# A change to a kernel

A Trainium2 kernel in raw Bass. Each change is traced through the code before it is run; then its result is given, and at the end why.

## The inputs

From the reference program:

~~~python
kernel_name = 'mk_gnn_resnorm_d4_gnn_r32_65c6c1'
~~~

The reference program's inputs, by name, type and shape:

~~~text
x: float32 [3125, 128]
src: int32 [53125]
dst: int32 [53125]
edge_attr_9: float32 [53125, 9]
edge_weight: float32 [53125]
L0_gnn_W_in: float32 [128, 128]
L0_gnn_b_in: float32 [128]
L0_gnn_Wq: float32 [128, 128]
L0_gnn_bq: float32 [128]
L0_gnn_Wk: float32 [128, 128]
L0_gnn_bk: float32 [128]
L0_gnn_Wv: float32 [128, 128]
L0_gnn_bv: float32 [128]
L2_gnn_W: float32 [128, 128]
L2_gnn_att_src: float32 [4, 32]
L2_gnn_att_dst: float32 [4, 32]
L2_gnn_bias: float32 [128]
L2_gnn_gamma: float32 [128]
L2_gnn_beta: float32 [128]
L3_gnn_w0: float32 [32, 1, 32]
L3_gnn_w1: float32 [32, 1, 32]
L3_gnn_w2: float32 [32, 1, 32]
L3_gnn_w3: float32 [32, 1, 32]
L3_gnn_w4: float32 [32, 1, 32]
~~~

## The kernel

This version passes the check below. Parts that the changes do not touch are left out, as marked.

~~~python
import numpy as np
import concourse.bass as bass
from concourse import mybir
from contextlib import ExitStack
F32 = mybir.dt.float32
I32 = mybir.dt.int32
ALU = mybir.AluOpType
ACT = mybir.ActivationFunctionType
AX = mybir.AxisListType.X
P = 128
N = 3125
E = 53125
D = 128
G = 4
GE = G * P
NG = 2 * -(-E // (2 * GE))
EP = NG * GE
TN = -(-N // P)
NC = TN * P
TW = TN + 1
NP = TW * P
PAD_DST = NC - 1
# ... lines 23 to 37 stand in the diff
        size = int(np.prod(shape[1:]))
        bank = self.stack.enter_context(self.nc.psum_tensor(f"{self.name}_{name}", [P, -(-size // 512) * 512], F32))
        dims = " ".join(f"d{k}" for k in range(1, len(shape)))
# ... lines 41 to 47 stand in the diff
    shape = list(ap.shape)
    return ap.unsqueeze(axis).to_broadcast(shape[:axis] + [n] + shape[axis:])
def prepare(nc, d, c):
    with Stage(nc, "prep") as s:
        zeros = s.sb("zeros", [P, NC])
        cur = s.sb("cur", [P, EP // P], I32)
        prv = s.sb("prv", [P, EP // P], I32)
        src = s.sb("src", [P, EP // P], I32)
        brk = s.sb("brk", [P, EP // P])
        key = s.sb("key", [P, EP // P])
        end = s.sb("end", [1, 1])
        iota_i = s.sb("iota_i", [P, P], I32)
        pid_i = s.sb("pid_i", [P, 1], I32)
        loaded, zeroed, made, iotas, ones, moved, brk_ready, key_ready, stored = (
            s.sem(n) for n in ("loaded", "zeroed", "made", "iotas", "ones", "moved", "brk_ready", "key_ready",
# ... lines 63 to 65 left out
        def _(sp):
            sp.dma_start(cur[:], d.dst[1:EP + 1].rearrange("(p c) -> p c", p=P)).then_inc(loaded, 16)
            sp.dma_start(prv[:], d.dst[0:EP].rearrange("(p c) -> p c", p=P)).then_inc(loaded, 16)
            sp.dma_start(src[:], d.src.rearrange("(p c) -> p c", p=P)).then_inc(loaded, 16)
            sp.dma_start(c.bases[:], d.bases).then_inc(loaded, 16)
# ... lines 71 to 75 left out
            sp.dma_start(d.A[TRASH:TRASH + P].rearrange("(p r) -> p r", p=P), zeros[:, 0:1]).then_inc(stored, 16)
            sp.dma_start(d.brk[EP:EP + 1].rearrange("(p r) -> p r", p=1), end[:]).then_inc(stored, 16)
            sp.wait_ge(brk_ready, 1)
            sp.dma_start(d.brk[0:EP].rearrange("(p c) -> p c", p=P), brk[:]).then_inc(stored, 16)
            sp.wait_ge(key_ready, 1)
            sp.dma_start(d.key.rearrange("(p c) -> p c", p=P), key[:]).then_inc(stored, 16)
            sp.wait_ge(loaded, 80)
            sp.wait_ge(stored, 16 * (TN + 4))
        @block.gpsimd
        def _(pool):
            nc.gpsimd.memset(c.ident[:], 1.0).then_inc(ones, 1)
            nc.gpsimd.memset(c.lower[:], 1.0).then_inc(ones, 1)
            nc.gpsimd.iota(iota_i[:], pattern=[[1, P]], base=0, channel_multiplier=0).then_inc(iotas, 1)
            nc.gpsimd.iota(pid_i[:], pattern=[[0, 1]], base=0, channel_multiplier=1).then_inc(iotas, 1)
            pool.wait_ge(ones, 2)
            nc.gpsimd.affine_select(out=c.ident[:], in_=c.ident[:], compare_op=ALU.is_equal, fill=0.0,
                                    base=0, pattern=[[-1, P]], channel_multiplier=1).then_inc(made, 1)
            nc.gpsimd.affine_select(out=c.lower[:], in_=c.lower[:], compare_op=ALU.is_gt, fill=0.0,
                                    base=0, pattern=[[-1, P]], channel_multiplier=1).then_inc(made, 1)
            pool.wait_ge(made, 2)
        @block.vector
        def _(dve):
            nc.vector.memset(zeros[:], 0.0).then_inc(zeroed, 1)
            nc.vector.memset(end[:], -MASK).then_inc(zeroed, 1)
            dve.wait_ge(iotas, 2)
            nc.vector.tensor_copy(c.iota[:], iota_i[:]).then_inc(moved, 1)
            nc.vector.tensor_copy(c.pid[:], pid_i[:]).then_inc(moved, 1)
            dve.wait_ge(loaded, 80)
            nc.vector.tensor_tensor(brk[:], prv[:], cur[:], ALU.subtract).then_inc(moved, 1)
            dve.wait_ge(moved, 3)
            nc.vector.tensor_scalar(c.trash[:], c.pid[:], float(TRASH), None, ALU.add).then_inc(moved, 1)
# ... lines 107 to 110 left out
def node_tables(nc, c, s, loads, fix, w_row, stores, hidden=None, b_row=None):
# ... lines 112 to 119 left out
    loaded, cleared, weights, chained, staged, transposed, xt_ready, hid, ht_ready, multiplied, rows_ready = (
        s.sem(n) for n in ("loaded", "cleared", "weights", "chained", "staged", "transposed", "xt_ready", "hid",
                           "ht_ready", "multiplied", "rows_ready"))
# ... lines 123 to 125 left out
    def _(sp):
# ... lines 127 to 138 left out
        count = [0]
# ... lines 140 to 162 left out
    def _(act):
# ... lines 164 to 172 left out
    def _(pe):
# ... lines 174 to 203 left out
def gat_tables(nc, d, c):
    H, HD = 4, 32
# ... lines 206 to 221 left out
TPW = D + 7 * U
def tensor_tables(nc, d, c):
    C0, C1 = (1 / 64) ** 0.5 / 10 ** 0.5, (3 / 96) ** 0.5 / 10 ** 0.5
    third = 3 ** -0.5
    scale = [C0, C1 * third, C1 * third, C0 * third, C1]
    with Stage(nc, "tpw") as s:
# ... lines 228 to 231 left out
        for i in range(3):
            comp = slice(U + i, P, 3)
            loads += [(v2[comp, i, :], d.w[2]), (sV[comp, 0, i, :], d.w[3]), (sV[comp, 1, i, :], d.w[4])]
        def clear(chain):
            chain(nc.vector.memset(w[:], 0.0))
            chain(nc.vector.memset(v2[:], 0.0))
        def finish(chain):
            chain(nc.vector.tensor_scalar(w[:, 0:U], w[:, 0:U], scale[0], None, ALU.mult))
            chain(nc.vector.tensor_scalar(w[:, U:D].rearrange("p (w i) -> p i w", i=3), v2[:], scale[2], None,
                                          ALU.mult))
            chain(nc.vector.tensor_scalar(sU, sU, scale[1], None, ALU.mult))
# ... lines 243 to 272 stand in the diff
        p_score = s.ps("p_score", [H, GE])
        p_top = s.ps("p_top", [P, G, H])
# ... lines 275 to 488 stand in the diff
        sq = s.sb("sq", [P, TN, D])
        stats = s.sb("stats", [P, 3, TN])
        rows = s.sb("rows", [P, 3, D])
        p_t = [s.ps(f"p_t{k}", [P, 4, P]) for k in range(7)]
        loaded, chained, quotient, flipped, asked, rooted, ended, stored = (
            s.sem(n) for n in ("loaded", "chained", "quotient", "flipped", "asked", "rooted", "ended", "stored"))
        block = s.block()
        quads = [(k, min(k + 4, TN)) for k in range(0, TN, 4)]
        x = c.x[:, 0:TN, :]
        yt, den = c.acc[:, 0, 0:NC], c.acc[:, 1, 0:NC]
        @block.sync
        def _(sp):
            if inner:
                for k in range(3):
                    sp.dma_start(rows[:, k, :], bc(inner[k], 0, P)).then_inc(loaded, 16)
# ... lines 504 to 511 left out
        def _(pe):
            pe.wait_ge(quotient, 1)
            for q, (a, z) in enumerate(quads):
                for t in range(a, z):
                    last = nc.tensor.transpose(p_t[q][:, t - a, :], c.acc[:, 0, t * P:(t + 1) * P], c.ident[:])
                last.then_inc(flipped, 1)
        @block.scalar
        def _(act):
# ... lines 520 to 524 left out
        def _(dve):
            count = [0]
            def chain(instruction):
                count[0] += 1
                instruction.then_inc(chained, 1)
                dve.wait_ge(chained, count[0])
            norms = [0]
            def layernorm():
# ... lines 533 to 538 left out
                nc.vector.tensor_scalar(var, var, 1.0 / D, EPS, ALU.mult, ALU.add).then_inc(asked, 1)
# ... lines 540 to 547 left out
            dve.sem_inc(quotient, 1)
            if inner:
                dve.wait_ge(loaded, 48)
            bias, gamma, beta = (bc(rows[:, k, :], 1, TN) for k in range(3))
            for q, (a, z) in enumerate(quads):
                dve.wait_ge(flipped, q + 1)
                other = bias[:, a:z, :] if inner else x[:, a:z, :]
                chain(nc.vector.tensor_tensor(y[:, a:z, :], p_t[q][:, 0:z - a, :], other, ALU.add))
            if inner:
                layernorm()
                chain(nc.vector.tensor_tensor(y[:], y[:], gamma, ALU.mult))
                chain(nc.vector.tensor_tensor(y[:], y[:], beta, ALU.add))
                chain(nc.vector.tensor_tensor(y[:], y[:], x, ALU.add))
            layernorm()
# ... lines 562 to 574 stand in the diff
        p_h = s.ps("p_h", [P, len(chunks) * CH])
        p_t = s.ps("p_t", [P, 4, P])
# ... lines 577 to 597 stand in the diff
        def _(pe):
            for q, (a, z) in enumerate(quads):
                if q:
                    pe.wait_ge(x01_ready, q)
                for t in range(a, z):
                    last = nc.tensor.transpose(p_t[:, t - a, :], c.x[:, t, :], c.ident[:])
                last.then_inc(x_flipped, 1)
            pe.wait_ge(h_ready, len(quads))
            pe.wait_ge(x01_ready, len(quads))
            pe.wait_ge(kept_in, 16 * KEEP)
# ... lines 608 to 614 stand in the diff
                        last = nc.tensor.matmul(p_h[:, a:z], h[:, k, :], rows[:, a:z], start=k == 0,
                                                stop=k == TN - 1)
                        if k == TN - 1:
                            last.then_inc(block_done, 1)
                    if KEEP <= k < TN - 1:
                        last.then_inc(used[slot], 1)
                    elif k == TN - 1:
                        pe.wait_ge(block_done, (i + 1) * len(chunks))
                        pe.sem_inc(used[slot], 1)
                for q, (a, z) in enumerate(quads):
                    pe.wait_ge(evacuated, i * len(chunks) + (z * P + CH - 1) // CH)
                    pe.wait_ge(h_ready, i * len(quads) + len(quads) + q)
                    for t in range(a, z):
                        last = nc.tensor.transpose(p_t[:, t - a, :], ht[:, t * P:(t + 1) * P], c.ident[:])
                    last.then_inc(flipped, 1)
                pe.wait_ge(h_ready, i * len(quads) + 2 * len(quads))
        @block.vector
        def _(dve):
            for q, (a, z) in enumerate(quads):
                dve.wait_ge(x_flipped, q + 1)
                nc.vector.tensor_scalar(x01[:, a * P:z * P], p_t[:, 0:z - a, :].rearrange("p t n -> p (t n)"),
                                        ALPHA, None, ALU.mult).then_inc(x01_ready, 1)
            with dve.Fori(0, STEPS) as i:
                for n, (a, z) in enumerate(chunks):
                    dve.wait_ge(block_done, i * len(chunks) + (n + 1))
                    nc.vector.scalar_tensor_tensor(ht[:, a:z], p_h[:, a:z], 1.0 - ALPHA, x01[:, a:z], ALU.mult,
                                                   ALU.add).then_inc(evacuated, 1)
        @block.scalar
        def _(act):
            for a, z in quads:
                nc.scalar.copy(h[:, a:z, :], c.x[:, a:z, :]).then_inc(h_ready, 1)
            with act.Fori(0, STEPS) as i:
                for q, (a, z) in enumerate(quads):
                    act.wait_ge(flipped, i * len(quads) + (q + 1))
                    nc.scalar.copy(h[:, a:z, :], p_t[:, 0:z - a, :]).then_inc(h_ready, 1)
def tensor_edges(nc, d, c):
    a, b6, c6 = 10 ** -0.5, 30 ** -0.5, 2 * 30 ** -0.5
    with Stage(nc, "tp") as s:
        two = range(2)
# ... lines 654 to 656 left out
        cols = [s.sb(f"cols{b}", [P, 4 * G], I32) for b in two]
        gat = [s.sb(f"gat{b}", [P, G, TPW]) for b in two]
        off = [s.sb(f"off{b}", [P, G]) for b in two]
        away = s.sb("away", [P, GE])
        pick = [s.sb(f"pick{b}", [P, G, P]) for b in two]
        msg = [s.sb(f"msg{b}", [P, G, 5, P]) for b in two]
        p_sum = [s.ps(f"p_sum{b}", [P, G, P]) for b in two]
        attr_in, passed, chained, offsets, awayed, picked, messages, summed, done = (
            s.sem(n) for n in ("attr_in", "passed", "chained", "offsets", "awayed", "picked", "messages", "summed",
                               "done"))
        ready = [s.sem(f"ready{b}") for b in two]
        gathered = [s.sem(f"gathered{b}") for b in two]
        block = s.block()
        @block.sync
        def _(sp):
# ... lines 672 to 678 left out
        def _(pool):
# ... lines 680 to 688 left out
        def _(act):
# ... lines 690 to 701 left out
        def _(dve):
# ... lines 703 to 718 left out
            with dve.Fori(0, NG // 2) as i:
# ... lines 720 to 741 left out
                for b in two:
                    g = i * 2 + b
                    dve.wait_ge(summed, g + 1)
                    for t in range(G):
                        base = dve.value_load(c.bases[0:1, bass.ds(g * G + t, 1)], min_val=0, max_val=NC - 1)
                        at = c.acc[:, 0, bass.ds(base, P)]
                        nc.vector.tensor_tensor(at, at, p_sum[b][:, t, :], ALU.add).then_inc(done, 1)
                        dve.wait_ge(done, g * G + (2 * G + t + 1))
        @block.tensor
        def _(pe):
            with pe.Fori(0, NG // 2) as i:
                for b in two:
                    g = i * 2 + b
                    pe.wait_ge(picked, g + 1)
                    pe.wait_ge(messages, (g + 1) * 6)
                    for t in range(G):
                        for k in range(5):
                            last = nc.tensor.matmul(p_sum[b][:, t, :], msg[b][:, t, k, :], pick[b][:, t, :],
                                                    start=k == 0, stop=k == 4)
                    last.then_inc(summed, 1)
# ... lines 762 to 764 left out
        self.src = args["src"]
        self.dst = args["dst"]
        self.bases = args["bases"]
        self.cols = args["cols"]
        self.wcol = args["wcol"]
# ... lines 770 to 781 left out
        self.bias = args["bias"]
# ... lines 783 to 787 left out
def build(nc, args, out, upto=12):
# ... lines 789 to 791 left out
    d.A = scratch("A", (NC * NC + P,))
    d.brk = scratch("brk", (EP + 1,))
    d.key = scratch("key", (EP,))
    d.q_rows = scratch("q_rows", (NP, D))
    d.kv_rows = scratch("kv_rows", (NP, 2 * D))
    d.xw_rows = scratch("xw_rows", (NP, D + 4))
    d.dst_rows = scratch("dst_rows", (NP, 4))
    d.tp_rows = scratch("tp_rows", (NP, TPW))
    with Stage(nc, "all") as s:
        c.x = s.sb("x", [P, TW, D])
        c.acc = s.sb("acc", [P, 2, NP])
        c.bases = s.sb("bases", [1, NG * G], I32)
        c.ident = s.sb("ident", [P, P])
        c.lower = s.sb("lower", [P, P])
        c.iota = s.sb("iota", [P, P])
        c.pid = s.sb("pid", [P, 1])
# ... lines 808 to 819 stand in the diff
                 lambda: tensor_edges(nc, d, c),
                 lambda: finish_layer(nc, d, c, "fin3", out=out)]
        for step in steps[:upto]:
            step()
def lay_out(inputs):
    a = {k: np.asarray(v) for k, v in inputs.items()}
    pad = EP - E
    src = np.concatenate([a["src"].astype(np.int32), np.arange(pad, dtype=np.int32)])
    dst = np.concatenate([a["dst"].astype(np.int32), np.full(pad, PAD_DST, np.int32)])
    w = np.concatenate([a["edge_weight"], np.zeros(pad, np.float32)])
# ... lines 830 to 833 left out
    bases = dst[::P]
    after = np.concatenate([dst[1:], np.full(1, NC, np.int32)])
    cols = np.concatenate([by_group(src), by_group(dst), by_group(np.repeat(bases, P)), by_group(after)], axis=2)
# ... lines 837 to 858 left out
~~~

## The check

Each version is built for the chip and then run in the instruction-level simulator with its race detector on. The run must end, and the outputs must be finite and agree with the reference within bounds. A version can fail by a data race, a semaphore race, a deadlock, NaN or inf, wrong values, a read of memory that it has not written, or a refusal by the build. The simulator fills memory that was never written with NaN and refuses most reads of bytes that still belong to an earlier tile. The race detector takes semaphore waits and drains, with what follows from them, as order. Queue order serves between TensorE's matmuls and transposes, except in the row-tile case below; on another engine it does not order a compute instruction's write after an earlier compute instruction's read, whatever the distance. It also counts as data races, when nothing orders them, two engines on one PSUM bank and 32-partition quadrant, reads included; two matmuls from different row tiles of one tiling mode into one bank and quadrant; and two Pool instructions in which different Q7 cores both read or both write the same 16 partitions, the cores being counted from each operand's start partition. A wait on an engine's compute instruction covers its earlier compute instructions. Most reads of SBUF or PSUM bytes last written under another tensor's name are refused, padding included.

## Change 1, to the kernel above

~~~diff
--- before.py
+++ after.py
@@ -23,15 +23,20 @@
 MASK = 1.0e30
 TRASH = NC * NC
 EPS = 1.0e-5
+RING = 4
 STEPS = 10
 ALPHA = 0.1
 class Stage:
     def __init__(self, nc, name):
-        self.nc, self.name, self.stack = nc, name, ExitStack()
+        self.nc, self.name, self.stack, self.sems = nc, name, ExitStack(), []
     def __enter__(self):
         return self
     def __exit__(self, *error):
-        return self.stack.__exit__(*error)
+        closed = self.stack.__exit__(*error)
+        if self.sems:
+            self.nc.clear_and_free_semaphores(self.sems)
+            self.nc.all_engine_barrier()
+        return closed
     def sb(self, name, shape, dtype=F32):
         return self.stack.enter_context(self.nc.sbuf_tensor(f"{self.name}_{name}", shape, dtype))
     def ps(self, name, shape):
@@ -41,7 +46,8 @@
         sizes = {f"d{k}": shape[k] for k in range(2, len(shape))}
         return bank[0:shape[0], 0:size].rearrange(f"p ({dims}) -> p {dims}", **sizes)
     def sem(self, name):
-        return self.stack.enter_context(self.nc.semaphore(f"{self.name}_{name}"))
+        self.sems.append(self.nc.alloc_semaphore(name=f"{self.name}_{name}"))
+        return self.sems[-1]
     def block(self):
         return self.stack.enter_context(self.nc.Block())
 def bc(ap, axis, n):
@@ -243,30 +249,45 @@
             for n in range(2):
                 chain(nc.vector.tensor_scalar(sV[:, n], sV[:, n], scale[3 + n], None, ALU.mult))
         node_tables(nc, c, s, loads, Fix(clear, finish), w, [(d.tp_rows, 0, TPW)])
-def softmax_edges(nc, d, c, name, H, window, table, V0, acc, scatter):
+def pipeline(engine, slot, ahead, behind=0):
+    first = -(-behind // RING)
+    last = (NG - ahead) // RING
+    for g in range(-ahead, first * RING):
+        slot(g // RING, g % RING)
+    with engine.Fori(first, last) as turn:
+        for place in range(RING):
+            slot(turn, place)
+    for g in range(last * RING, NG + behind):
+        slot(g // RING, g % RING)
+def later(turn, place, k):
+    return turn + (place + k) // RING, (place + k) % RING
+def inside(turn, place):
+    return not isinstance(turn, int) or 0 <= turn * RING + place < NG
+def softmax_edges(nc, d, c, name, H, window, table, V0, scatter):
     dots = H == 8
     WD, TD, HD = window.shape[1], table.shape[1], D // H
+    acc = c.acc
     with Stage(nc, name) as s:
-        two = range(2)
-        cols = [s.sb(f"cols{b}", [P, 4 * G], I32) for b in two]
-        dst_row = [s.sb(f"dst_row{b}", [P, GE], I32) for b in two]
-        brk_row = [s.sb(f"brk_row{b}", [H, GE + 1]) for b in two]
-        win = [s.sb(f"win{b}", [P, G, WD]) for b in two]
-        gat = [s.sb(f"gat{b}", [P, G, TD]) for b in two]
-        off = [s.sb(f"off{b}", [P, 2, G]) for b in two]
+        ring = range(RING)
+        cols = [s.sb(f"cols{b}", [P, 4 * G], I32) for b in ring]
+        dst_row = [s.sb(f"dst_row{b}", [P, GE], I32) for b in ring]
+        brk_row = [s.sb(f"brk_row{b}", [H, GE + 1]) for b in ring]
+        win = [s.sb(f"win{b}", [P, G, WD]) for b in ring]
+        gat = [s.sb(f"gat{b}", [P, G, TD]) for b in ring]
+        off = [s.sb(f"off{b}", [P, 2, G]) for b in ring]
         away = s.sb("away", [P, 2, GE])
-        pick = [s.sb(f"pick{b}", [P, G, P]) for b in two]
-        pick_t = [s.sb(f"pick_t{b}", [P, G, P]) for b in two]
+        pick = [s.sb(f"pick{b}", [P, G, P]) for b in ring]
+        pick_t = [s.sb(f"pick_t{b}", [P, G, P]) for b in ring]
         prod = s.sb("prod", [P, G, D])
-        score = [s.sb(f"score{b}", [P, G, H]) for b in two]
+        score = [s.sb(f"score{b}", [P, G, H]) for b in ring]
         run = s.sb("run", [H, GE])
-        top = [s.sb(f"top{b}", [H, GE]) for b in two]
+        top = [s.sb(f"top{b}", [H, GE]) for b in ring]
         step_up = s.sb("step_up", [H, 1])
         decay = s.sb("decay", [H, 1])
         decay_f = s.sb("decay_f", [P, 1])
         less = s.sb("less", [P, G, H])
         prob = s.sb("prob", [P, G, D])
-        count = [s.sb(f"count{b}", [P, 2, G]) for b in two]
+        count = [s.sb(f"count{b}", [P, 2, G]) for b in ring]
         msg = s.sb("msg", [P, G, D])
         spread = s.sb("spread", [H, P])
         p_exp = s.ps("p_exp", [P, G, WD])
@@ -275,214 +296,256 @@
         p_decay = s.ps("p_decay", [P, 1])
         p_sum = s.ps("p_sum", [P, G, 2, P])
         if scatter:
-            key_row = [s.sb(f"key_row{b}", [P, GE]) for b in two]
-            wcol = [s.sb(f"wcol{b}", [P, G]) for b in two]
+            key_row = [s.sb(f"key_row{b}", [P, GE]) for b in ring]
+            wcol = [s.sb(f"wcol{b}", [P, G]) for b in ring]
             key = s.sb("key", [P, G])
-            same = s.sb("same", [P, G, P])
+            earlier = s.sb("earlier", [P, GE])
+            same = [s.sb(f"same{t}", [P, (t + 1) * P]) for t in range(G)]
             repeats = s.sb("repeats", [P, G])
             first = s.sb("first", [P, G])
             to_f = s.sb("to_f", [P, G])
-            to = [s.sb(f"to{b}", [P, G], I32) for b in two]
-            add = [s.sb(f"add{b}", [P, G]) for b in two]
+            to = [s.sb(f"to{b}", [P, G], I32) for b in ring]
+            add = [s.sb(f"add{b}", [P, G]) for b in ring]
             p_add = s.ps("p_add", [P, G])
-            same_ready, added, targets, added_up = (
-                s.sem(n) for n in ("same_ready", "added", "targets", "added_up"))
-        ready = [s.sem(f"ready{b}") for b in two]
-        gathered = [s.sem(f"gathered{b}") for b in two]
-        (passed, offsets, messages, done, picked, expanded, scored, flipped, topped, lowered, exped, weighed, summed, vec, spread_ready,
-         awayed) = (s.sem(n) for n in ("passed", "offsets", "messages", "done", "picked", "expanded", "scored", "flipped", "topped", "lowered",
-                                       "exped", "weighed", "summed", "vec", "spread_ready", "awayed"))
+            same_ready, added, targets, sums, added_up = (
+                s.sem(n) for n in ("same_ready", "added", "targets", "sums", "added_up"))
+        ready = [s.sem(f"ready{b}") for b in ring]
+        gathered = [s.sem(f"gathered{b}") for b in ring]
+        (passed, began, offsets, awayed, picked, expanded, scored, flipped, topped, topped_t, decayed, decayed_f,
+         lowered, exped, messages, summed, offset_steps, score_steps, top_steps, rescaled, done) = (s.sem(n) for n in (
+             "passed", "began", "offsets", "awayed", "picked", "expanded", "scored", "flipped", "topped",
+             "topped_t", "decayed", "decayed_f", "lowered", "exped", "messages", "summed", "offset_steps",
+             "score_steps", "top_steps", "rescaled", "done"))
         LOADS = (3 + G + (2 if scatter else 0)) * 16
-        VEC = 3 + G + (1 if dots else 5) + (G + 4 if scatter else 0)
+        STARTS = 3 + (2 if scatter else 0)
         pattern = "p t (d h) -> p t d h" if dots else "p t (h d) -> p t h d"
         block = s.block()
         @block.sync
         def _(sp):
-            with sp.Fori(0, NG // 2) as i:
-                for b in two:
-                    g = i * 2 + b
-                    sp.wait_ge(done, g + 1)
-                    sp.dma_start(cols[b][:], d.cols[bass.ds(g, 1), :, :]).then_inc(ready[b], 16)
-                    sp.dma_start(dst_row[b][:], bc(d.dst[bass.ds(g * GE + 1, GE)], 0, P)).then_inc(ready[b], 16)
-                    sp.dma_start(brk_row[b][:], bc(d.brk[bass.ds(g * GE, GE + 1)], 0, H)).then_inc(ready[b], 16)
-                    if scatter:
-                        sp.dma_start(key_row[b][:], bc(d.key[bass.ds(g * GE, GE)], 0, P)).then_inc(ready[b], 16)
-                        sp.dma_start(wcol[b][:], d.wcol[bass.ds(g, 1), :, :]).then_inc(ready[b], 16)
-                    for t in range(G):
-                        base = sp.value_load(c.bases[0:1, bass.ds(g * G + t, 1)], min_val=0, max_val=NC - 1)
-                        sp.dma_start(win[b][:, t, :], window[bass.ds(base, P), :]).then_inc(ready[b], 16)
+            def load(turn, b):
+                if isinstance(turn, int) and turn == 0:
+                    pass
+                else:
+                    sp.wait_ge(done, turn * (RING * G) + (b - RING + 1) * G)
+                g = turn * RING + b
+                sp.dma_start(cols[b][:], d.cols[bass.ds(g, 1), :, :]).then_inc(ready[b], 16)
+                sp.dma_start(dst_row[b][:], bc(d.dst[bass.ds(g * GE + 1, GE)], 0, P)).then_inc(ready[b], 16)
+                sp.dma_start(brk_row[b][:], bc(d.brk[bass.ds(g * GE, GE + 1)], 0, H)).then_inc(ready[b], 16)
+                if scatter:
+                    sp.dma_start(key_row[b][:], bc(d.key[bass.ds(g * GE, GE)], 0, P)).then_inc(ready[b], 16)
+                    sp.dma_start(wcol[b][:], d.wcol[bass.ds(g, 1), :, :]).then_inc(ready[b], 16)
+                for t in range(G):
+                    base = sp.value_load(c.bases[0:1, bass.ds(g * G + t, 1)], min_val=0, max_val=NC - 1)
+                    sp.dma_start(win[b][:, t, :], window[bass.ds(base, P), :]).then_inc(ready[b], 16)
+            for b in ring:
+                load(0, b)
+            with sp.Fori(1, NG // RING) as turn:
+                for b in ring:
+                    load(turn, b)
         @block.gpsimd
         def _(pool):
-            with pool.Fori(0, NG // 2) as i:
-                for b in two:
-                    g = i * 2 + b
-                    pool.wait_ge(ready[b], (i + 1) * LOADS)
+            def gather(turn, b):
+                pool.wait_ge(ready[b], (turn + 1) * LOADS)
+                pool.sem_inc(passed, 1)
+                for t in range(G):
+                    pool.indirect_dma_start(
+                        gat[b][:, t, :], None, table,
+                        bass.IndirectOffsetOnAxis(ap=cols[b][:, t:t + 1], axis=0)).then_inc(gathered[b], 16)
+            def slot(turn, b):
+                if scatter and inside(turn, b):
+                    g = turn * RING + b
+                    pool.wait_ge(targets, g + 1)
+                    pool.wait_ge(sums, g + 1)
                     pool.sem_inc(passed, 1)
                     for t in range(G):
                         pool.indirect_dma_start(
-                            gat[b][:, t, :], None, table,
-                            bass.IndirectOffsetOnAxis(ap=cols[b][:, t:t + 1], axis=0)).then_inc(gathered[b], 16)
-                    if scatter:
-                        pool.wait_ge(targets, (g + 1) * 2)
-                        pool.sem_inc(passed, 1)
-                        for t in range(G):
-                            pool.indirect_dma_start(
-                                d.A.rearrange("(n o) -> n o", o=1),
-                                bass.IndirectOffsetOnAxis(ap=to[b][:, t:t + 1], axis=0),
-                                add[b][:, t:t + 1], None, compute_op=ALU.add).then_inc(added_up, 16)
-                            pool.wait_ge(added_up, (g * G + (t + 1)) * 16)
-                            pool.sem_inc(passed, 1)
+                            d.A.rearrange("(n o) -> n o", o=1),
+                            bass.IndirectOffsetOnAxis(ap=to[b][:, t:t + 1], axis=0),
+                            add[b][:, t:t + 1], None, compute_op=ALU.add).then_inc(added_up, 16)
+                if inside(*later(turn, b, 2)):
+                    gather(*later(turn, b, 2))
+                if scatter and inside(turn, b):
+                    pool.wait_ge(added_up, (turn * RING + (b + 1)) * (G * 16))
+                    pool.sem_inc(passed, 1)
+            pipeline(pool, slot, 2)
         @block.scalar
         def _(act):
-            with act.Fori(0, NG // 2) as i:
-                for b in two:
-                    g = i * 2 + b
-                    act.wait_ge(offsets, (g + 1) * 2)
-                    act.wait_ge(ready[b], (i + 1) * LOADS)
+            def one_hots(turn, b):
+                g = turn * RING + b
+                act.wait_ge(offsets, (g + 1) * 2)
+                act.wait_ge(ready[b], (turn + 1) * LOADS)
+                for t in range(G):
+                    nc.scalar.activation(away[:, 0, t * P:(t + 1) * P], dst_row[b][:, t * P:(t + 1) * P], ACT.Abs,
+                                         bias=off[b][:, 1, t:t + 1]).then_inc(awayed, 1)
+                    nc.scalar.activation(away[:, 1, t * P:(t + 1) * P], c.iota[:], ACT.Abs,
+                                         bias=off[b][:, 0, t:t + 1]).then_inc(awayed, 1)
+                act.wait_ge(awayed, (g + 1) * (2 * G))
+                nc.scalar.activation(pick_t[b][:], away[:, 0, :].rearrange("p (t e) -> p t e", t=G), ACT.Relu,
+                                     scale=-1.0, bias=1.0).then_inc(picked, 1)
+                if dots:
+                    nc.scalar.activation(pick[b][:], away[:, 1, :].rearrange("p (t e) -> p t e", t=G), ACT.Relu,
+                                         scale=-1.0, bias=1.0).then_inc(picked, 1)
+                else:
                     for t in range(G):
-                        nc.scalar.activation(away[:, 0, t * P:(t + 1) * P], dst_row[b][:, t * P:(t + 1) * P], ACT.Abs,
-                                             bias=off[b][:, 1, t:t + 1]).then_inc(awayed, 1)
-                        nc.scalar.activation(away[:, 1, t * P:(t + 1) * P], c.iota[:], ACT.Abs,
-                                             bias=off[b][:, 0, t:t + 1]).then_inc(awayed, 1)
-                    act.wait_ge(awayed, (g + 1) * 2 * G)
-                    nc.scalar.activation(pick_t[b][:], away[:, 0, :].rearrange("p (t e) -> p t e", t=G), ACT.Relu,
-                                         scale=-1.0, bias=1.0).then_inc(picked, 1)
-                    if dots:
-                        nc.scalar.activation(pick[b][:], away[:, 1, :].rearrange("p (t e) -> p t e", t=G), ACT.Relu,
-                                             scale=-1.0, bias=1.0).then_inc(picked, 1)
-                    else:
-                        for t in range(G):
-                            last = nc.scalar.activation(pick[b][:, t, :], away[:, 1, t * P:(t + 1) * P], ACT.Relu,
-                                                        scale=count[b][:, 1, t:t + 1], bias=count[b][:, 0, t:t + 1])
-                        last.then_inc(picked, 1)
-                    act.wait_ge(picked, (g + 1) * 2)
-                    act.wait_ge(topped, g + 1)
-                    nc.scalar.activation(decay[:], step_up[:], ACT.Exp, scale=-1.0).then_inc(exped, 1)
-                    act.wait_ge(lowered, g + 1)
-                    nc.scalar.activation(
-                        prob[:].rearrange(pattern, h=H), bc(less[:], 2, HD) if dots else bc(less[:], 3, HD),
-                        ACT.Exp).then_inc(exped, 1)
+                        last = nc.scalar.activation(pick[b][:, t, :], away[:, 1, t * P:(t + 1) * P], ACT.Relu,
+                                                    scale=count[b][:, 1, t:t + 1], bias=count[b][:, 0, t:t + 1])
+                    last.then_inc(picked, 1)
+                act.wait_ge(picked, (g + 1) * 2)
+            def probabilities(turn, b):
+                act.wait_ge(lowered, turn * RING + (b + 1))
+                nc.scalar.activation(
+                    prob[:].rearrange(pattern, h=H), bc(less[:], 2, HD) if dots else bc(less[:], 3, HD),
+                    ACT.Exp).then_inc(exped, 1)
+            def decays(turn, b):
+                act.wait_ge(topped, turn * RING + (b + 1))
+                nc.scalar.activation(decay[:], step_up[:], ACT.Exp, scale=-1.0).then_inc(decayed, 1)
+            def slot(turn, b):
+                for k, stage in ((0, probabilities), (2, one_hots), (1, decays)):
+                    if inside(*later(turn, b, k)):
+                        stage(*later(turn, b, k))
+            pipeline(act, slot, 2)
         @block.vector
         def _(dve):
-            dve.sem_inc(done, 2)
+            def link(instruction, done_to, turn, b, n, steps):
+                instruction.then_inc(done_to, 1)
+                dve.wait_ge(done_to, turn * (RING * steps) + (b * steps + n))
+            def offset(turn, b):
+                src, dst, base, after = (cols[b][:, k * G:(k + 1) * G] for k in range(4))
+                g = turn * RING + b
+                dve.wait_ge(ready[b], (turn + 1) * LOADS)
+                if not dots:
+                    link(nc.vector.tensor_tensor(count[b][:, 1, :], after, dst, ALU.not_equal), offset_steps, turn, b, 1, 3)
+                    link(nc.vector.tensor_scalar(count[b][:, 0, :], count[b][:, 1, :], 1.0, None, ALU.add),
+                         offset_steps, turn, b, 2, 3)
+                    link(nc.vector.tensor_scalar(count[b][:, 1, :], count[b][:, 0, :], -1.0, None, ALU.mult),
+                         offset_steps, turn, b, 3, 3)
+                nc.vector.tensor_tensor(off[b][:, 0, :], base, dst, ALU.subtract).then_inc(offsets, 1)
+                nc.vector.tensor_scalar(off[b][:, 1, :], base, c.pid[:], -1.0, ALU.add,
+                                        ALU.mult).then_inc(offsets, 1)
+                if scatter:
+                    link(nc.vector.scalar_tensor_tensor(key[:], dst, float(NC), src, ALU.mult, ALU.add), offset_steps, turn, b, 1, 3)
+                    for t in range(G):
+                        nc.vector.scalar_tensor_tensor(
+                            same[t][:], key_row[b][:, 0:(t + 1) * P], key[:, t:t + 1], earlier[:, (G - 1 - t) * P:],
+                            ALU.is_equal, ALU.mult, accum_out=repeats[:, t:t + 1]).then_inc(same_ready, 1)
+                    dve.wait_ge(same_ready, (g + 1) * G)
+                    nc.vector.tensor_scalar(first[:], repeats[:], 0.0, None, ALU.is_equal)
+                    link(nc.vector.tensor_scalar(to_f[:], key[:], c.trash[:], None, ALU.subtract), offset_steps, turn, b, 2, 3)
+                    link(nc.vector.tensor_tensor(to_f[:], to_f[:], first[:], ALU.mult), offset_steps, turn, b, 3, 3)
+                    if isinstance(turn, int) and turn == 0:
+                        pass
+                    else:
+                        dve.wait_ge(gathered[b], turn * (G * 16))
+                    nc.vector.tensor_scalar(to[b][:], to_f[:], c.trash[:], None, ALU.add).then_inc(targets, 1)
+            def total_weight(turn, b):
+                dve.wait_ge(added, turn * RING + (b + 1))
+                nc.vector.tensor_tensor(add[b][:], p_add[:], wcol[b][:], ALU.add).then_inc(sums, 1)
+            def scores(turn, b):
+                g = turn * RING + b
+                dve.wait_ge(gathered[b], (turn + 1) * (G * 16))
+                dve.wait_ge(expanded, g + 1)
+                if dots:
+                    link(nc.vector.tensor_tensor(prod[:], p_exp[:], gat[b][:, :, 0:D], ALU.mult), score_steps, turn, b, 1, 1 if dots else 2)
+                    nc.vector.tensor_reduce(score[b][:], prod[:].rearrange("p t (d h) -> p t h d", h=H), AX,
+                                            ALU.add).then_inc(scored, 1)
+                else:
+                    link(nc.vector.tensor_tensor(prod[:, :, 0:H], p_exp[:], gat[b][:, :, D:D + H], ALU.add),
+                         score_steps, turn, b, 1, 1 if dots else 2)
+                    link(nc.vector.tensor_scalar(prod[:, :, H:2 * H], prod[:, :, 0:H], 0.2, None, ALU.mult),
+                         score_steps, turn, b, 2, 1 if dots else 2)
+                    nc.vector.tensor_tensor(score[b][:], prod[:, :, 0:H], prod[:, :, H:2 * H],
+                                            ALU.max).then_inc(scored, 1)
+            def maxima(turn, b):
+                before = top[(b - 1) % RING][:, GE - 1:GE]
+                dve.wait_ge(flipped, turn * RING + (b + 1))
+                link(nc.vector.tensor_tensor_scan(run[:], brk_row[b][:, 0:GE], p_score[:], before, ALU.add,
+                                                  ALU.max), top_steps, turn, b, 1, 2)
+                link(nc.vector.tensor_tensor_scan(top[b][:, ::-1], brk_row[b][:, GE:0:-1], run[:, ::-1], -MASK,
+                                                  ALU.add, ALU.max), top_steps, turn, b, 2, 2)
+                nc.vector.tensor_scalar(step_up[:], top[b][:, 0:1], before, 0.0, ALU.subtract,
+                                        ALU.max).then_inc(topped, 1)
+            def lower(turn, b):
+                dve.wait_ge(topped_t, turn * RING + (b + 1))
+                nc.vector.tensor_tensor(less[:], score[b][:], p_top[:], ALU.subtract).then_inc(lowered, 1)
+                dve.wait_ge(decayed_f, turn * RING + (b + 1))
+                nc.vector.tensor_copy(decay_f[:], p_decay[:]).then_inc(rescaled, 1)
+            def message(turn, b):
+                dve.wait_ge(exped, turn * RING + (b + 1))
+                nc.vector.tensor_tensor(msg[:], gat[b][:, :, V0:V0 + D], prob[:], ALU.mult).then_inc(messages, 1)
+            def accumulate(turn, b):
+                g = turn * RING + b
+                dve.wait_ge(summed, g + 1)
+                dve.wait_ge(rescaled, g * 2 + 1)
+                for t in range(G):
+                    base = dve.value_load(c.bases[0:1, bass.ds(g * G + t, 1)], min_val=0, max_val=NC - 1)
+                    if t == 0:
+                        at = acc[:, :, bass.ds(base, 1)]
+                        nc.vector.tensor_scalar(at, at, decay_f[:], None, ALU.mult).then_inc(rescaled, 1)
+                        dve.wait_ge(rescaled, (g + 1) * 2)
+                    at = acc[:, :, bass.ds(base, P)]
+                    nc.vector.tensor_tensor(at, at, p_sum[:, t, :, :], ALU.add).then_inc(done, 1)
+                    dve.wait_ge(done, g * G + (t + 1))
+            def slot(turn, b):
+                for k, stage in ((0, lower), (1, scores), (0, message), (2, offset), (1, maxima),
+                                 (2, total_weight if scatter else None), (0, accumulate)):
+                    if stage and inside(*later(turn, b, k)):
+                        stage(*later(turn, b, k))
             heads = c.ident[0:H, 0:H]
             if dots:
                 view, like = spread[:].rearrange("h (d k) -> h d k", k=H), bc(heads, 1, HD)
             else:
                 view, like = spread[:].rearrange("h (k d) -> h k d", k=H), bc(heads, 2, HD)
-            nc.vector.tensor_copy(view, like).then_inc(spread_ready, 1)
-            nc.vector.memset(top[1][:], -MASK).then_inc(spread_ready, 1)
-            nc.vector.memset(acc[:], 0.0).then_inc(spread_ready, 1)
-            dve.wait_ge(spread_ready, 3)
-            with dve.Fori(0, NG // 2) as i:
-                for b in two:
-                    g = i * 2 + b
-                    n = [0]
-                    def step(instruction, wait=True):
-                        n[0] += 1
-                        instruction.then_inc(vec, 1)
-                        if wait:
-                            dve.wait_ge(vec, g * VEC + n[0])
-                    src, dst, base, after = (cols[b][:, k * G:(k + 1) * G] for k in range(4))
-                    dve.wait_ge(ready[b], (i + 1) * LOADS)
-                    if not dots:
-                        step(nc.vector.tensor_tensor(count[b][:, 1, :], after, dst, ALU.not_equal))
-                        step(nc.vector.tensor_scalar(count[b][:, 0, :], count[b][:, 1, :], 1.0, None, ALU.add))
-                        step(nc.vector.tensor_scalar(count[b][:, 1, :], count[b][:, 0, :], -1.0, None, ALU.mult))
-                    nc.vector.tensor_tensor(off[b][:, 0, :], base, dst, ALU.subtract).then_inc(offsets, 1)
-                    nc.vector.tensor_scalar(off[b][:, 1, :], base, c.pid[:], -1.0, ALU.add,
-                                            ALU.mult).then_inc(offsets, 1)
-                    dve.wait_ge(gathered[b], (i + 1) * G * 16)
-                    if scatter:
-                        step(nc.vector.scalar_tensor_tensor(key[:], dst, float(NC), src, ALU.mult, ALU.add))
-                        for t in range(G):
-                            step(nc.vector.scalar_tensor_tensor(
-                                same[:, t, :], key_row[b][:, t * P:(t + 1) * P], key[:, t:t + 1], c.lower[:],
-                                ALU.is_equal, ALU.mult), t == G - 1)
-                        nc.vector.tensor_reduce(repeats[:], same[:], AX, ALU.add).then_inc(same_ready, 1)
-                        dve.wait_ge(same_ready, g + 1)
-                        step(nc.vector.tensor_scalar(first[:], repeats[:], 0.0, None, ALU.is_equal), False)
-                        step(nc.vector.tensor_scalar(to_f[:], key[:], c.trash[:], None, ALU.subtract))
-                        step(nc.vector.tensor_tensor(to_f[:], to_f[:], first[:], ALU.mult))
-                        nc.vector.tensor_scalar(to[b][:], to_f[:], c.trash[:], None, ALU.add).then_inc(targets, 1)
-                        dve.wait_ge(added, g + 1)
-                        nc.vector.tensor_tensor(add[b][:], p_add[:], wcol[b][:], ALU.add).then_inc(targets, 1)
-                    dve.wait_ge(expanded, g + 1)
-                    if dots:
-                        step(nc.vector.tensor_tensor(prod[:], p_exp[:], gat[b][:, :, 0:D], ALU.mult))
-                        nc.vector.tensor_reduce(score[b][:], prod[:].rearrange("p t (d h) -> p t h d", h=H), AX,
-                                                ALU.add).then_inc(scored, 1)
-                    else:
-                        step(nc.vector.tensor_tensor(prod[:, :, 0:H], p_exp[:], gat[b][:, :, D:D + H], ALU.add))
-                        step(nc.vector.tensor_scalar(prod[:, :, H:2 * H], prod[:, :, 0:H], 0.2, None, ALU.mult))
-                        nc.vector.tensor_tensor(score[b][:], prod[:, :, 0:H], prod[:, :, H:2 * H],
-                                                ALU.max).then_inc(scored, 1)
-                    dve.wait_ge(flipped, g + 1)
-                    step(nc.vector.tensor_tensor_scan(run[:], brk_row[b][:, 0:GE], p_score[:],
-                                                      top[1 - b][:, GE - 1:GE], ALU.add, ALU.max))
-                    step(nc.vector.tensor_tensor_scan(top[b][:, ::-1], brk_row[b][:, GE:0:-1], run[:, ::-1],
-                                                      -MASK, ALU.add, ALU.max))
-                    nc.vector.tensor_scalar(step_up[:], top[b][:, 0:1], top[1 - b][:, GE - 1:GE], 0.0,
-                                            ALU.subtract, ALU.max).then_inc(topped, 1)
-                    dve.wait_ge(weighed, 2 * g + 1)
-                    nc.vector.tensor_tensor(less[:], score[b][:],
-                                            p_top[:],
-                                            ALU.subtract).then_inc(lowered, 1)
-                    dve.wait_ge(exped, 2 * g + 2)
-                    nc.vector.tensor_tensor(msg[:], gat[b][:, :, V0:V0 + D], prob[:], ALU.mult).then_inc(messages, 1)
-                    dve.wait_ge(weighed, 2 * g + 2)
-                    step(nc.vector.tensor_copy(decay_f[:], p_decay[:]))
-                    dve.wait_ge(summed, g + 1)
-                    for t in range(G):
-                        base = dve.value_load(c.bases[0:1, bass.ds(g * G + t, 1)], min_val=0, max_val=NC - 1)
-                        if t == 0:
-                            at = acc[:, :, bass.ds(base, 1)]
-                            step(nc.vector.tensor_scalar(at, at, decay_f[:], None, ALU.mult))
-                        at = acc[:, :, bass.ds(base, P)]
-                        instruction = nc.vector.tensor_tensor(at, at, p_sum[:, t, :, :], ALU.add)
-                        if t < G - 1:
-                            step(instruction)
-                        else:
-                            instruction.then_inc(done, 1)
-                            dve.wait_ge(done, g + 3)
-                    assert n[0] == VEC
+            nc.vector.tensor_copy(view, like).then_inc(began, 1)
+            nc.vector.memset(top[RING - 1][:], -MASK).then_inc(began, 1)
+            nc.vector.memset(acc[:], 0.0).then_inc(began, 1)
+            if scatter:
+                nc.vector.memset(earlier[:, 0:GE - P], 1.0).then_inc(began, 1)
+                nc.vector.tensor_copy(earlier[:, GE - P:], c.lower[:]).then_inc(began, 1)
+            dve.wait_ge(began, STARTS)
+            pipeline(dve, slot, 2)
         @block.tensor
         def _(pe):
-            pe.wait_ge(spread_ready, 3)
-            with pe.Fori(0, NG // 2) as i:
-                for b in two:
-                    g = i * 2 + b
-                    pe.wait_ge(ready[b], (i + 1) * LOADS)
-                    pe.wait_ge(picked, g * 2 + 1)
-                    for t in range(G):
-                        last = nc.tensor.matmul(p_exp[:, t, :], pick_t[b][:, t, :], win[b][:, t, :],
-                                                start=True, stop=True)
-                    last.then_inc(expanded, 1)
-                    if scatter:
-                        pe.wait_ge(same_ready, g + 1)
-                        for t in range(G):
-                            last = nc.tensor.matmul(p_add[:, t:t + 1], same[:, t, :], wcol[b][:, t:t + 1],
-                                                    start=True, stop=True)
-                        last.then_inc(added, 1)
-                    pe.wait_ge(scored, g + 1)
-                    for t in range(G):
-                        last = nc.tensor.transpose(p_score[:, t * P:(t + 1) * P], score[b][:, t, :], c.ident[:])
-                    last.then_inc(flipped, 1)
-                    pe.wait_ge(topped, g + 1)
-                    for t in range(G):
-                        last = nc.tensor.matmul(p_top[:, t, :], top[b][:, t * P:(t + 1) * P], c.ident[0:H, 0:H],
-                                                start=True, stop=True)
-                    last.then_inc(weighed, 1)
-                    pe.wait_ge(exped, 2 * g + 1)
-                    nc.tensor.matmul(p_decay[:], spread[:], decay[:], start=True,
-                                     stop=True).then_inc(weighed, 1)
-                    pe.wait_ge(picked, g * 2 + 2)
-                    pe.wait_ge(messages, g + 1)
-                    for t in range(G):
-                        nc.tensor.matmul(p_sum[:, t, 0, :], msg[:, t, :], pick[b][:, t, :], start=True, stop=True)
-                        last = nc.tensor.matmul(p_sum[:, t, 1, :], prob[:, t, :], pick[b][:, t, :],
-                                                start=True, stop=True)
-                    last.then_inc(summed, 1)
+            def expand(turn, b):
+                pe.wait_ge(ready[b], (turn + 1) * LOADS)
+                pe.wait_ge(picked, turn * (RING * 2) + (b * 2 + 2))
+                for t in range(G):
+                    last = nc.tensor.matmul(p_exp[:, t, :], pick_t[b][:, t, :], win[b][:, t, :], start=True,
+                                            stop=True)
+                last.then_inc(expanded, 1)
+            def add_weights(turn, b):
+                pe.wait_ge(same_ready, (turn * RING + (b + 1)) * G)
+                for t in range(G):
+                    for u in range(t, G):
+                        last = nc.tensor.matmul(p_add[:, t:t + 1], same[u][:, t * P:(t + 1) * P],
+                                                wcol[b][:, u:u + 1], start=u == t, stop=u == G - 1)
+                last.then_inc(added, 1)
+            def flip(turn, b):
+                pe.wait_ge(scored, turn * RING + (b + 1))
+                for t in range(G):
+                    last = nc.tensor.transpose(p_score[:, t * P:(t + 1) * P], score[b][:, t, :], c.ident[:])
+                last.then_inc(flipped, 1)
+            def maxima(turn, b):
+                pe.wait_ge(topped, turn * RING + (b + 1))
+                for t in range(G):
+                    last = nc.tensor.matmul(p_top[:, t, :], top[b][:, t * P:(t + 1) * P], c.ident[0:H, 0:H],
+                                            start=True, stop=True)
+                last.then_inc(topped_t, 1)
+                pe.wait_ge(decayed, turn * RING + (b + 1))
+                nc.tensor.matmul(p_decay[:], spread[:], decay[:], start=True, stop=True).then_inc(decayed_f, 1)
+            def sum_up(turn, b):
+                pe.wait_ge(messages, turn * RING + (b + 1))
+                for t in range(G):
+                    nc.tensor.matmul(p_sum[:, t, 0, :], msg[:, t, :], pick[b][:, t, :], start=True, stop=True)
+                    last = nc.tensor.matmul(p_sum[:, t, 1, :], prob[:, t, :], pick[b][:, t, :], start=True,
+                                            stop=True)
+                last.then_inc(summed, 1)
+            def slot(turn, b):
+                for k, stage in ((1, flip), (0, sum_up), (2, add_weights if scatter else None), (1, maxima),
+                                 (2, expand)):
+                    if stage and inside(*later(turn, b, k)):
+                        stage(*later(turn, b, k))
+            pe.wait_ge(began, STARTS)
+            pipeline(pe, slot, 2)
 def finish_layer(nc, d, c, name, divide=None, inner=None, out=None):
     with Stage(nc, name) as s:
         y = s.sb("y", [P, TN, D])
@@ -562,13 +625,13 @@
             chain(nc.vector.tensor_copy(x, y[:]))
             dve.sem_inc(ended, 1)
 def propagate(nc, d, c):
-    RING, KEEP = 4, 5
+    SLOTS, KEEP = 4, 5
     CH = 512
     chunks = [(k, min(k + CH, NC)) for k in range(0, NC, CH)]
-    assert (TN - KEEP) % RING == 0
+    assert (TN - KEEP) % SLOTS == 0
     with Stage(nc, "prop") as s:
         kept = s.sb("kept", [P, KEEP, NC])
-        ring = [s.sb(f"ring{k}", [P, NC]) for k in range(RING)]
+        ring = [s.sb(f"ring{k}", [P, NC]) for k in range(SLOTS)]
         h = s.sb("h", [P, TN, D])
         ht = c.acc[:, 0, 0:NC]
         x01 = s.sb("x01", [P, NC])
@@ -577,21 +640,21 @@
         kept_in, x_flipped, x01_ready, h_ready, evacuated, block_done, flipped, started = (
             s.sem(n) for n in ("kept_in", "x_flipped", "x01_ready", "h_ready", "evacuated", "block_done",
                                "flipped", "started"))
-        landed = [s.sem(f"landed{k}") for k in range(RING)]
-        used = [s.sem(f"used{k}") for k in range(RING)]
+        landed = [s.sem(f"landed{k}") for k in range(SLOTS)]
+        used = [s.sem(f"used{k}") for k in range(SLOTS)]
         block = s.block()
-        turns = (TN - KEEP) // RING
+        turns = (TN - KEEP) // SLOTS
         quads = [(k, min(k + 4, TN)) for k in range(0, TN, 4)]
         A = d.A[0:NC * NC].rearrange("(k p r) -> k p r", k=TN, p=P)
         @block.sync
         def _(sp):
             for k in range(KEEP):
                 sp.dma_start(kept[:, k, :], A[k]).then_inc(kept_in, 16)
-            for k in range(RING):
+            for k in range(SLOTS):
                 sp.sem_inc(used[k], 1)
             with sp.Fori(0, STEPS) as i:
                 for k in range(KEEP, TN):
-                    slot, turn = (k - KEEP) % RING, (k - KEEP) // RING
+                    slot, turn = (k - KEEP) % SLOTS, (k - KEEP) // SLOTS
                     sp.wait_ge(used[slot], i * turns + (turn + 1))
                     sp.dma_start(ring[slot][:], A[k]).then_inc(landed[slot], 16)
         @block.tensor
@@ -608,7 +671,7 @@
             with pe.Fori(0, STEPS) as i:
                 for k in range(TN):
                     if k >= KEEP:
-                        slot, turn = (k - KEEP) % RING, (k - KEEP) // RING
+                        slot, turn = (k - KEEP) % SLOTS, (k - KEEP) // SLOTS
                         pe.wait_ge(landed[slot], (i * turns + (turn + 1)) * 16)
                     rows = kept[:, k, :] if k < KEEP else ring[slot][:]
                     for n, (a, z) in enumerate(chunks):
@@ -808,12 +871,12 @@
         c.trash = s.sb("trash", [P, 1])
         steps = [lambda: prepare(nc, d, c),
                  lambda: attention_tables(nc, d, c),
-                 lambda: softmax_edges(nc, d, c, "attn", 8, d.q_rows, d.kv_rows, D, c.acc, True),
+                 lambda: softmax_edges(nc, d, c, "attn", 8, d.q_rows, d.kv_rows, D, True),
                  lambda: finish_layer(nc, d, c, "fin0", divide=0.0, out=out if upto == 4 else None),
                  lambda: propagate(nc, d, c),
                  lambda: finish_layer(nc, d, c, "fin1", out=out if upto == 6 else None),
                  lambda: gat_tables(nc, d, c),
-                 lambda: softmax_edges(nc, d, c, "gat", 4, d.dst_rows, d.xw_rows, 0, c.acc, False),
+                 lambda: softmax_edges(nc, d, c, "gat", 4, d.dst_rows, d.xw_rows, 0, False),
                  lambda: finish_layer(nc, d, c, "fin2", divide=1e-16, inner=(d.bias, d.gamma, d.beta),
                                       out=out if upto == 9 else None),
                  lambda: tensor_tables(nc, d, c),
~~~

### Trace

1. Hunks in order.
- Constants and `Stage`: `RING = 4`; semaphores come from `alloc_semaphore` and are cleared after the stack closes, followed by a barrier.
- Helpers: `pipeline`, `later`, `inside`.
- `softmax_edges` buffers: `cols`, `dst_row`, `brk_row`, `win`, `gat`, `off`, `pick`, `pick_t`, `score`, `top`, `count`, `key_row`, `wcol`, `to`, `add` go from two to four copies. `earlier` and `same[t]` are new.
- `softmax_edges` engines: the Pool, ACT, DVE and PE streams become staged slots with new semaphores. The four scatter DMAs of a group lose the wait between them.
- `propagate`: local `RING` becomes `SLOTS`, still 4.
- `build`: the `acc` argument goes.

2. Trips. 53125/1024 rounds up to 52, so NG = 104. With ahead = 2, `first` = 0 and `last` = 102//4 = 25. The prologue is slots -2 and -1, the loop covers 0..99, the tail 100..103. Slot (24,3) with k=2 gives (25,1), group 101. Slot (25,2) with k=2 gives 104, which `inside` drops. Every stage meets groups 0..103 once.

3. Does the cross-engine order deadlock? For slot s:
- DVE runs lower(s), scores(s+1), message(s), offset(s+2), maxima(s+1), total_weight(s+2), accumulate(s).
- PE runs flip(s+1), sum_up(s), add_weights(s+2), maxima(s+1), expand(s+2).
- ACT runs probabilities(s), one_hots(s+2), decays(s+1).

PE sum_up(s) needs `messages` s+1, and message(s) itself waits only for probabilities(s), which follows lower(s). SP's load of s+2 needs `done` of s-2. At (1,0) it waits for 16-12 = 4, group 0's four adds. Pool slot s needs `targets` and `sums` of s, made in DVE slot s-2. No cycle appears.

4. Single-copy buffers.
- `prob`(s) waits on `lowered`, after DVE passed `summed` of s-1.
- `less`(s) follows the wait on `exped` of s-1.
- `decay` and `step_up` for s+1 follow `decayed_f` of s, waited in lower(s).
- `prod` is rewritten only after `flipped`, which needs `scored`.
- `msg` follows `summed`.
- `same[t]` is rewritten after `added` of the previous group.
- `to_f` and `first` are separated by the next `offset_steps` wait, which covers earlier DVE work.

5. PSUM. attn takes p_exp 1, p_score 1, p_top 1, p_decay 1, p_sum 2 and p_add 1: 7 banks. expand(s+2) writes p_exp after PE saw `topped` of s+1, later than DVE's read in scores(s+1). p_top and p_decay are guarded by that same `topped`. p_score is rewritten after `scored` of the next group, p_sum after the next `messages`, p_add after the next `same_ready`. In p_add, column t finishes u=t..3 before column t+1 begins, so its start flag clears no open sum; the Trainium skill says such a clear covers the whole bank.

6. Ring buffers. SP rewrites slot b only after `done` of g-4, which follows that group's gather, one-hots, expand and sum. Is `to[b]` safe? offset waits `gathered[b], turn * (G * 16)`, which names the gather of g-4, issued before the scatter of g-4. That wait alone does not cover it. scores(g-1), earlier in the same DVE slot, waits for the gather of g-1; Pool issued that after `pool.wait_ge(added_up, ...)` for g-4. `to[b]` and `add[b]` are therefore ordered.

7. Counts. `offset_steps` makes 3 per group in both modes. `score_steps` makes 1 or 2, matching its multiplier. `top_steps` makes 2. `rescaled` is 2g+1 after the copy and 2g+2 after the multiply. `began` receives 5 with scatter, 3 without. `added_up` is awaited at the full 64 per group.

8. Space for attn. The ring costs about 18.7 KB times 4, near 75 KB; single buffers add about 20 KB and the shared tensors about 43 KB, well under the usable amount. The new operands `same[t]`, `key_row` and the tail of `earlier` each have (t+1)*128 columns. `earlier` is fully written before `began` passes 5. Whether 16 base loads per loop body fit the registers is not visible.

9. Deduplication values. `same[u]` marks earlier equal keys across the whole group, and add_weights gives each edge its later duplicates' weights, to which total_weight adds its own `wcol`. The first occurrence receives the total; later ones get index `c.trash`, that is TRASH + partition. Real targets are distinct inside a group.

10. Are the four concurrent scatters disjoint? Removed: `pool.wait_ge(added_up, (g * G + (t + 1)) * 16)` after each t. Now four `compute_op=ALU.add` DMAs are issued back to back, with one wait at the end of the slot. Inside one DMA the trash rows differ by partition. Across t they do not: if edges (t=1, p) and (t=3, p) are both repeats, both accumulate into A[TRASH+p] while in flight. The Trainium skill warns that nothing holds an accumulate's bytes between its read and its write, and asks for a wait on the earlier DMA's semaphore. The queue gives no such order.

11. How often? If edges were uniform, about 17 per node would give near 136 repeats in all, or 1.3 per group. Two repeats of one group sharing a partition would be expected about 0.6 times over 104 groups. The collision harms only trash, which lies outside A[0:NC*NC] as `propagate` reads it, so values survive. It is still an unordered pair on DRAM, and a check that takes the indexed destination as all of A would meet it in the first group.

12. Stage exit. Clearing follows the block's close, and a barrier follows the clear. Waits inside the streams consume the final `done` and `added_up`. The builder's own ordering there is not printed. `propagate` is a consistent rename.

13. Weighing. The schedule, PSUM and ring reuse close. The one open access is the four accumulating scatters sharing trash rows with no wait between them. It is likely on the data or on a whole-tensor footprint, but not certain. The forecast is a data race on `d.A`, with a pass close behind.

Verdict before the run: it fails with a data race (chance of passing: 46 in 100).

### Result

The version passed the check.

## Why change 1 passed

A near version failed with a semaphore race:

~~~text
SemaphoreRace: SP (I-135) waits for semaphore $101 qkv_cleared >= 1 but is not ordered after Pool (I-130) (cleared it to 0), which can make it false again: on hardware the wait may pass before that, after it, or never.
~~~

From that version to this one:

~~~diff
--- before.py
+++ after.py
@@ -34,5 +34,7 @@
     def __exit__(self, *error):
         closed = self.stack.__exit__(*error)
-        self.nc.clear_and_free_semaphores(self.sems)
+        if self.sems:
+            self.nc.clear_and_free_semaphores(self.sems)
+            self.nc.all_engine_barrier()
         return closed
     def sb(self, name, shape, dtype=F32):
~~~

The riskiest place is the new stage exit. `sem` now calls `alloc_semaphore`, and `__exit__` closes the stack, runs `clear_and_free_semaphores(self.sems)` and then `all_engine_barrier()`. Freed numbers can go to the next stage, so a clear meant for the old stage can hit a semaphore that already bears a new name.

The near version had the clear without the barrier. Its message shows this: SP (I-135) waits for `$101 qkv_cleared >= 1` and is not ordered after Pool (I-130), which cleared it to 0. Likely I-130 is the exit clear of the stage before `qkv`; the message does not name that stage. SP could reach its wait before or after Pool's clear.

The barrier holds every engine until Pool has cleared, so no later stage's wait or increment can overtake it. The `if self.sems` test skips the clear and the barrier for a stage with no semaphores; `build` shows none made in its `"all"` stage. The rule, that a clear must be ordered before any wait on the reused number that it can make false again, comes from the message. The Trainium skill states that engines run in parallel and synchronise only through semaphores, which is why program order across engines gives none.

The trace in hindsight. Steps 10 and 11 led to the wrong forecast in step 13. They read the four `compute_op=ALU.add` scatters without a wait as a likely race. The hazard rule itself is sound, but an overlap needs two repeats of one group on the same partition, since `c.trash` is `c.pid` plus `TRASH`. Firsts have distinct keys: `earlier` spans the whole group.

Step 11's own estimate leaves about even odds of no such pair at all. Its remark that a check with a whole-tensor footprint would meet the pair in the first group is a true conditional, but step 13 counted such a check as likely; the pass shows that this checker does not fail these scatters on that ground. What the chip would do with such a pair was not run; a lost add there would touch only rows from `TRASH` on.

Step 12 named the barrier but gave the exit only a few sentences and never asked what happens when the next stage reuses a cleared number. The sequence `alloc_semaphore`, `clear_and_free_semaphores`, `all_engine_barrier` in `Stage` shows that question plainly.

To carry over. When a change makes stages clear and free their semaphores, check that something orders every engine's first wait or increment in the next stage after the clear. For unordered accumulating scatters, work out which rows can truly coincide before forecasting a race.
